# A change to a kernel

A Trainium2 kernel in raw Bass. Each change is traced through the code before it is run; then its result is given, and at the end why.

## The inputs

From the reference program:

~~~python
kernel_name = 'mk_xattn_ffn_d1_seqx_r8_2f834d'
~~~

The reference program's inputs, by name, type and shape:

~~~text
x: float32 [32, 128, 128]
ctx_1024: float32 [32, 128, 128]
L0_xattn_wq_w: float32 [16, 128, 8]
L0_xattn_wq_b: float32 [16, 8]
L0_xattn_wk_w: float32 [16, 128, 8]
L0_xattn_wk_b: float32 [16, 8]
L0_xattn_wv_w: float32 [16, 128, 8]
L0_xattn_wv_b: float32 [16, 8]
L0_xattn_wo_w: float32 [128, 128]
L0_xattn_wo_b: float32 [128]
L0_ffn_norm_w: float32 [128]
L0_ffn_w1: float32 [512, 128]
L0_ffn_w3: float32 [512, 128]
L0_ffn_w2: float32 [128, 512]
L0_ffn_gate_w: float32 [8, 128]
L0_ffn_a1: float32 [8, 16, 128]
L0_ffn_b1: float32 [8, 512, 16]
L0_ffn_a3: float32 [8, 16, 128]
L0_ffn_b3: float32 [8, 512, 16]
L0_ffn_a2: float32 [8, 16, 512]
L0_ffn_b2: float32 [8, 128, 16]
~~~

## The kernel

This version passes the check below. Parts that the changes do not touch are left out, as marked.

~~~python
from contextlib import ExitStack
import concourse.bass as bass
from concourse import mybir
F32 = mybir.dt.float32
F32R = mybir.dt.float32r
BF16 = mybir.dt.bfloat16
U32 = mybir.dt.uint32
ALU = mybir.AluOpType
ACT = mybir.ActivationFunctionType
AX_X = mybir.AxisListType.X
BATCH, SEQ, D = 32, 128, 128
HEADS, DK = 16, 8
FF, EXPERTS, RANK, TOP = 512, 8, 16, 2
ER = EXPERTS * RANK
P = 128
TILES = 4
BLK = TILES * SEQ
BLOCKS = BATCH // TILES
CHUNKS = FF // P
LN_EPS, RMS_EPS = 1e-5, 1e-6
LORA_SCALE = 32.0 / 16.0
STEPS = [(0, 0), (1, 0), (0, 1), (1, 1), (2, 0), (3, 0), (2, 1), (3, 1)]
SILU_RING = 4
TERMS = ((0, 0), (0, 1), (1, 0))
class Signal:
    def __init__(self, sem, per_block):
        self.sem, self.per_block = sem, per_block
    def of(self, block, n=None):
        return block * self.per_block + (self.per_block if n is None else n)
def build_program(nc: bass.Bass, x, ctx_t, wq, wq_b, wkv, wkv_b, wo_t, wo_b, norm_w, gate_t, w1_t, w3_t,
                  w2_t, a1_t, a3_t, a2_t, b1, b3, b2, head_mask, identity, expert_iota, out):
    with ExitStack() as ctx:
        def sb(name, shape, dt=F32):
            return ctx.enter_context(nc.sbuf_tensor(name, shape, dt))
        def psum(name):
            return ctx.enter_context(nc.psum_tensor(name, [P, BLK], F32))
        def sem(name):
            return ctx.enter_context(nc.semaphore(name))
        def signal(name, per_block=1):
            return Signal(sem(name), per_block)
# ... lines 41 to 59 left out
        w13 = [sb("w13_hi", [P, 2, FF], F32R), sb("w13_lo", [P, 2, FF], F32R)]
        a13_raw = sb("a13_raw", [P, 2, ER])
        a13 = [sb("a13_hi", [P, 2, ER], F32R), sb("a13_lo", [P, 2, ER], F32R)]
        b13_raw = sb("b13_raw", [P, 2, FF])
        b13 = [sb("b13_hi", [P, 2, FF], F32R), sb("b13_lo", [P, 2, FF], F32R)]
        w2a2_raw = sb("w2a2_raw", [P, CHUNKS, D + ER])
        w2a2 = [sb("w2a2_hi", [P, CHUNKS, D + ER], F32R), sb("w2a2_lo", [P, CHUNKS, D + ER], F32R)]
        b2_raw = sb("b2_raw", [P, D])
        b2_split = [sb("b2_hi", [P, D], F32R), sb("b2_lo", [P, D], F32R)]
# ... lines 69 to 111 left out
        silu = sb("silu", [P, SILU_RING, BLK])
        act_first = sb("act_first", [P, CHUNKS, BLK])
        act_second = sb("act_second", [P, 2, BLK])
        scaled = sb("scaled", [P, CHUNKS, BLK])
        total = sb("total", [P, CHUNKS, BLK])
        b_split = [sb("b_hi", [P, CHUNKS, BLK], F32R), sb("b_lo", [P, CHUNKS, BLK], F32R)]
        z_split = [sb("z_hi", [P, CHUNKS, BLK], F32R), sb("z_lo", [P, CHUNKS, BLK], F32R)]
        v_parts = sb("v_parts", [P, 2, BLK])
        v = sb("v", [P, BLK])
# ... lines 121 to 124 left out
        h3_ps = [psum("h3_ps0"), psum("h3_ps1")]
        z_ps, b_ps = psum("z_ps"), psum("b_ps")
        even_ps, odd_ps = psum("even_ps"), psum("odd_ps")
        ident_in = sem("ident_in")
# ... lines 129 to 202 left out
        act_done = signal("act_done", len(STEPS))
        scaled_done = signal("scaled_done", CHUNKS)
        total_done = signal("total_done", CHUNKS)
        b_hi_done = signal("b_hi_done", CHUNKS)
        b_lo_done = signal("b_lo_done", CHUNKS)
        z_hi_done = signal("z_hi_done", CHUNKS)
        z_lo_done = signal("z_lo_done", CHUNKS)
        a2z_mm = signal("a2z_mm")
        a2b_mm = signal("a2b_mm")
        v_part_done = signal("v_part_done", 2)
        v_done = signal("v_done")
# ... lines 214 to 220 left out
        def tile4(ap):
            return ap[:].rearrange("p (t d) -> p t d", t=TILES)
        def as_f32(ap):
            return ap.bitcast(F32)
        def all_iterations(eng, iteration):
            iteration(0, tail_too=False, late=True, early=True)
            with eng.Fori(1, BLOCKS - 2) as b:
                iteration(b, tail_too=True, late=True, early=True)
            iteration(BLOCKS - 2, tail_too=True, late=True, early=False)
            iteration(BLOCKS - 1, tail_too=True, late=False, early=False)
        block = ctx.enter_context(nc.Block())
        @block.sync
        def _(sp):
            def load(n):
                sp.wait_ge(xn_done.sem, xn_done.of(n - 1))
                sp.wait_ge(x_bias_done.sem, x_bias_done.of(n - 1))
                sp.dma_start(x_in[:].rearrange("p t d -> p (t d)"), x[:, bass.ds(n * BLK, BLK)]).then_inc(x_loaded.sem, 16)
                sp.wait_ge(kv_mm.sem, kv_mm.of(n - 1))
                sp.dma_start(ctx_in[:], ctx_t[:, bass.ds(n * BLK, BLK)]).then_inc(ctx_loaded.sem, 16)
            def store(n):
                sp.wait_ge(y_done.sem, y_done.of(n))
                sp.dma_start(out[:, bass.ds(n * BLK, BLK)], y[:].rearrange("p t d -> p (t d)")).then_inc(stored.sem, 16)
# ... lines 243 to 251 left out
            sp.dma_start(w2a2_raw[:, :, 0:D], w2_t.rearrange("(c p) d -> p c d", p=P)).then_inc(down_w_in, 16)
            sp.dma_start(w2a2_raw[:, :, D:D + ER], a2_t.rearrange("(c p) e -> p c e", p=P)).then_inc(down_w_in, 16)
            sp.dma_start(b2_raw[:], b2).then_inc(down_w_in, 16)
            def iteration(b, tail_too, late, early):
                if early:
                    load(b + 2)
                if tail_too:
                    store(b - 1)
# ... lines 260 to 262 left out
        QKV_W_IN, ATTN_W_IN, LORA_W_IN, HIDDEN_W_IN, DOWN_W_IN = 4 * 16, 4 * 16, 4 * 16, 4 * 16, 3 * 16
        @block.tensor
        def _(pe):
            def turn(dst, src):
                for t in range(TILES):
                    mm = nc.tensor.transpose(dst[:, t * P:(t + 1) * P], src[:, t, :], ident[:])
                return mm
            def by_tile(dst, stationary, moving):
                for t in range(TILES):
                    mm = nc.tensor.matmul(dst[:, t * P:(t + 1) * P], stationary(t), moving(t), start=True, stop=True)
                return mm
            def early_half(n, even, odd, after_late):
                pe.wait_ge(xn_done.sem, xn_done.of(n))
# ... lines 276 to 280 left out
                pe.wait_ge(ctx_loaded.sem, ctx_loaded.of(n))
                for half, bank in ((0, even), (1, odd)):
                    if half == 1:
                        pe.wait_ge(xn_t_done.sem, xn_t_done.of(n))
# ... lines 285 to 287 left out
                    for j in range(2):
                        t = 2 * half + j
                        mm = nc.tensor.matmul(bank[:, j * 2 * P:(j + 1) * 2 * P], ctx_in[:, t * SEQ:(t + 1) * SEQ],
                                              wkv_sb[:], start=True, stop=True)
                    mm.then_inc(kv_mm.sem, 1)
                    yield
                pe.wait_ge(xn_t_done.sem, xn_t_done.of(n))
                pe.wait_ge(kv_done.sem, kv_done.of(n, 1))
                nc.tensor.matmul(even[:], wq_sb[:], xn_t[:], start=True, stop=True).then_inc(q_mm.sem, 1)
                yield
                pe.wait_ge(kv_done.sem, kv_done.of(n))
# ... lines 299 to 308 left out
            def late_half(n, after_tail=False, after_ratio=False, after_early=False):
# ... lines 310 to 320 left out
                turn(odd_ps, tok).then_inc(tok_t_mm.sem, 1)
                yield
                pe.wait_ge(tok_t_done.sem, tok_t_done.of(n))
                by_tile(even_ps, lambda t: tok_t[:, t * P:(t + 1) * P], lambda t: gate_sb[:]).then_inc(logits_mm.sem, 1)
                yield
                pe.wait_ge(t_hi_done.sem, t_hi_done.of(n))
                pe.wait_ge(t_lo_done.sem, t_lo_done.of(n))
                for s, bank in ((0, odd_ps), (1, even_ps)):
                    if s == 1:
                        pe.wait_ge(logits_done.sem, logits_done.of(n))
                    for i, (w, m) in enumerate(TERMS):
                        mm = nc.tensor.matmul(bank[:], a13[w][:, s, :], t_split[m][:], start=(i == 0), stop=(i == 2))
                    mm.then_inc(u_mm.sem, 1)
                    yield
                for k, bank in ((0, odd_ps), (1, even_ps)):
                    if not after_early:
                        pe.wait_ge(u_hi_done.sem, u_hi_done.of(n, k + 1))
                        pe.wait_ge(u_lo_done.sem, u_lo_done.of(n, k + 1))
                    elif k == 0:
                        pe.wait_ge(kv_done.sem, kv_done.of(n + 1))
                    else:
                        pe.wait_ge(q_t_done.sem, q_t_done.of(n + 1))
                    pe.wait_ge(spread_done.sem, spread_done.of(n, k + 1))
                    by_tile(bank, lambda t: spread[:, k, t].rearrange("p e r -> p (e r)"), lambda t: ident_bf[:])\
                        .then_inc(masks_mm.sem, 1)
                    yield
                pe.wait_ge(wide_ratio_done.sem, wide_ratio_done.of(n))
                pe.wait_ge(masks_done.sem, masks_done.of(n, 1))
                turn(odd_ps, wide_ratio).then_inc(ratio_mm.sem, 1)
                yield
            def hidden(b, n, first):
                c, k = STEPS[n]
                cols = slice(c * P, (c + 1) * P)
                for s, banks, free, done in ((0, h1_ps, silu_done, h1_mm), (1, h3_ps, act_done, h3_mm)):
                    if n >= 2:
                        pe.wait_ge(free.sem, free.of(b, n - 1))
                    elif not first:
                        pe.wait_ge(free.sem, free.of(b - 1, len(STEPS) + n - 1))
                    if k == 0:
                        for i, (w, m) in enumerate(TERMS):
                            nc.tensor.matmul(banks[n % 2][:], w13[w][:, s, cols], t_split[m][:], start=(i == 0),
                                             stop=False, skip_group_check=True)
                    if s == 0 and n == 0:
                        pe.wait_ge(um_first.sem, um_first.of(b))
                    if s == 0 and n == 2:
                        pe.wait_ge(um_diff.sem, um_diff.of(b))
                    for i, (w, m) in enumerate(TERMS):
                        mm = nc.tensor.matmul(banks[n % 2][:], b13[w][:, s, cols], um[k][m][:, s, :], start=False,
                                              stop=(i == 2), skip_group_check=True)
                    mm.then_inc(done.sem, 1)
            def a2_products(b, chunks):
                for bank, cols, split, lo_done, done in ((z_ps, slice(D, D + ER), z_split, z_lo_done, a2z_mm),
                                                         (b_ps, slice(D, D + ER), b_split, b_lo_done, a2b_mm)):
                    for c in chunks:
                        pe.wait_ge(lo_done.sem, lo_done.of(b, c + 1))
                        for i, (w, m) in enumerate(TERMS):
                            mm = nc.tensor.matmul(bank[:], w2a2[w][:, c, cols], split[m][:, c, :],
                                                  start=(c == 0 and i == 0), stop=(c == CHUNKS - 1 and i == 2))
                    if chunks[-1] == CHUNKS - 1:
                        mm.then_inc(done.sem, 1)
            def w2_product(b, c):
                if c == 0:
                    pe.wait_ge(v_part_done.sem, v_part_done.of(b, 1))
                for i, (w, m) in enumerate(TERMS):
                    nc.tensor.matmul(z_ps[:], w2a2[w][:, c, 0:D], z_split[m][:, c, :], start=(c == 0 and i == 0),
                                     stop=False, skip_group_check=True)
            def b2_product(b):
                pe.wait_ge(v_hi_done.sem, v_hi_done.of(b))
                pe.wait_ge(v_lo_done.sem, v_lo_done.of(b))
                for i, (w, m) in enumerate(TERMS):
                    mm = nc.tensor.matmul(z_ps[:], b2_split[w][:], v_split[m][:], start=False, stop=(i == 2),
                                          skip_group_check=True)
                mm.then_inc(o_t_mm.sem, 1)
            def tail(b, after_early=False, after_masks=False):
                pe.wait_ge(o_t_done.sem, o_t_done.of(b))
                if after_early:
                    pe.wait_ge(ktv_done.sem, ktv_done.of(b + 2))
                if after_masks:
                    pe.wait_ge(masks_done.sem, masks_done.of(b + 1))
                for t in range(TILES):
                    mm = nc.tensor.transpose(even_ps[:, t * P:(t + 1) * P], o_t[:, t * P:(t + 1) * P], ident[:])
                mm.then_inc(y_mm.sem, 1)
            def iteration(b, tail_too, late, early):
                first = not tail_too
                late_steps = late_half(b + 1, after_tail=not first, after_ratio=first, after_early=early) \
                    if late else iter(())
                early_steps = early_half(b + 2, even_ps, odd_ps, after_late=True) if early else iter(())
                hidden(b, 0, first)
                if tail_too:
                    tail(b - 1, after_early=late, after_masks=not late)
                hidden(b, 1, first)
                next(late_steps, None)
                hidden(b, 2, first)
                next(late_steps, None)
                hidden(b, 3, first)
                hidden(b, 4, first)
                hidden(b, 5, first)
                next(late_steps, None)
                hidden(b, 6, first)
                next(late_steps, None)
                next(late_steps, None)
                hidden(b, 7, first)
                next(late_steps, None)
                next(early_steps, None)
                a2_products(b, range(CHUNKS - 1))
                next(early_steps, None)
                a2_products(b, range(CHUNKS - 1, CHUNKS))
                next(early_steps, None)
                w2_product(b, 0)
                next(early_steps, None)
                next(late_steps, None)
                w2_product(b, 1)
                next(late_steps, None)
                next(late_steps, None)
                w2_product(b, 2)
                next(early_steps, None)
                w2_product(b, 3)
                next(early_steps, None)
                b2_product(b)
                next(late_steps, None)
                next(early_steps, None)
            pe.wait_ge(ident_in, 16)
            first_early = early_half(0, even_ps, odd_ps, after_late=False)
            second_early = early_half(1, z_ps, b_ps, after_late=False)
            first_late = late_half(0)
            next(first_early)
            pe.wait_ge(qkv_w_in, QKV_W_IN)
            for _ in first_early:
                pass
            next(second_early)
            pe.wait_ge(attn_w_in, ATTN_W_IN)
            next(first_late)
            next(second_early)
            next(second_early)
            next(first_late)
            next(second_early)
            next(second_early)
            next(second_early)
            next(first_late)
            pe.wait_ge(gate_w_ready, 1)
            pe.wait_ge(ident_bf_ready, 1)
            pe.wait_ge(w_lo_ready, 1)
            for _ in first_late:
                pass
            next(second_early, None)
            pe.wait_ge(w_lo_ready, 5)
            all_iterations(pe, iteration)
            pe.wait_ge(y_done.sem, y_done.of(BLOCKS - 2))
            tail(BLOCKS - 1)
        @block.scalar
        def _(sc):
            def early_xn_t(n, odd=odd_ps):
                sc.wait_ge(xn_t_mm.sem, xn_t_mm.of(n))
                nc.scalar.copy(xn_t[:], odd[:]).then_inc(xn_t_done.sem, 1)
            def early_q(n, even=even_ps):
                sc.wait_ge(q_mm.sem, q_mm.of(n))
                nc.scalar.activation(q_t[:], even[:], ACT.Identity, bias=bq_sb[:, 0:1]).then_inc(q_t_done.sem, 1)
            def early_exp(n):
                sc.wait_ge(o_shifted.sem, o_shifted.of(n))
                nc.scalar.activation(e_o[:], e_o[:], ACT.Exp).then_inc(o_exp.sem, 1)
            def late_heads_t(n):
                sc.wait_ge(heads_t_mm.sem, heads_t_mm.of(n))
                nc.scalar.copy(heads_t[:], odd_ps[:]).then_inc(heads_t_done.sem, 1)
            def late_tok_t(n):
                sc.wait_ge(tok_t_mm.sem, tok_t_mm.of(n))
                nc.scalar.copy(tok_t[:], odd_ps[:]).then_inc(tok_t_done.sem, 1)
                nc.scalar.copy(t_split[0][:], odd_ps[:]).then_inc(t_hi_done.sem, 1)
            def late_gap(n):
                sc.wait_ge(gap_done.sem, gap_done.of(n))
                nc.scalar.activation(e_gap[:], gap[:], ACT.Exp).then_inc(e_gap_done.sem, 1)
            def late_u_hi(n, s):
                sc.wait_ge(u_mm.sem, u_mm.of(n, s + 1))
                nc.scalar.copy(u_hi[:, s, :], (odd_ps, even_ps)[s][:]).then_inc(u_hi_done.sem, 1)
            def late_spread(n, k):
                done = (onehot_done, onehot_diff)[k]
                sc.wait_ge(done.sem, done.of(n))
                src = onehot[:, 2 * k].unsqueeze(3).to_broadcast([P, TILES, EXPERTS, RANK])
                nc.scalar.copy(spread[:, k], src).then_inc(spread_done.sem, 1)
            def late_wide_ratio(n):
                sc.wait_ge(e_gap_done.sem, e_gap_done.of(n))
                nc.scalar.copy(wide_ratio[:], e_gap[:].unsqueeze(2).to_broadcast([P, TILES, P]))\
                    .then_inc(wide_ratio_done.sem, 1)
            def late_mask(n, k, first=False):
                sc.wait_ge(masks_mm.sem, masks_mm.of(n, k + 1))
                if not first:
                    sc.wait_ge(v_part_done.sem, v_part_done.of(n - 1, k + 1))
                nc.scalar.copy(masks[:, k, :], (odd_ps, even_ps)[k][:]).then_inc(masks_done.sem, 1)
            def late_ratio(n):
                sc.wait_ge(ratio_mm.sem, ratio_mm.of(n))
                nc.scalar.copy(ratio[:], odd_ps[:]).then_inc(ratio_done.sem, 1)
            def residual(b, first):
                sc.wait_ge(x1_done.sem, x1_done.of(b))
                if not first:
                    sc.wait_ge(y_done.sem, y_done.of(b - 1))
                nc.scalar.copy(res[:], x1[:]).then_inc(res_done.sem, 1)
            def silu_step(b, n):
                sc.wait_ge(h1_mm.sem, h1_mm.of(b, n + 1))
                nc.scalar.activation(silu[:, n % SILU_RING, :], h1_ps[n % 2][:], ACT.Silu).then_inc(silu_done.sem, 1)
            def high(b, c):
                sc.wait_ge(scaled_done.sem, scaled_done.of(b, c + 1))
                nc.scalar.copy(b_split[0][:, c, :], scaled[:, c, :]).then_inc(b_hi_done.sem, 1)
                sc.wait_ge(total_done.sem, total_done.of(b, c + 1))
                nc.scalar.copy(z_split[0][:, c, :], total[:, c, :]).then_inc(z_hi_done.sem, 1)
            def output_t(b):
                sc.wait_ge(o_t_mm.sem, o_t_mm.of(b))
                nc.scalar.copy(o_t[:], z_ps[:]).then_inc(o_t_done.sem, 1)
            def iteration(b, tail_too, late, early):
                if tail_too:
                    output_t(b - 1)
                silu_step(b, 0)
                silu_step(b, 1)
                if late:
                    late_heads_t(b + 1)
                residual(b, first=not tail_too)
# ... lines 535 to 539 left out
                silu_step(b, 5)
                if late:
                    late_tok_t(b + 1)
                silu_step(b, 6)
                if late:
                    late_u_hi(b + 1, 0)
                silu_step(b, 7)
                if late:
                    late_u_hi(b + 1, 1)
                high(b, 2)
                if early:
                    early_xn_t(b + 2)
                high(b, 3)
                if late:
                    late_spread(b + 1, 0)
                    late_spread(b + 1, 1)
                    late_gap(b + 1)
                    late_wide_ratio(b + 1)
                if early:
                    early_q(b + 2)
                sc.wait_ge(v_done.sem, v_done.of(b))
                nc.scalar.copy(v_split[0][:], v[:]).then_inc(v_hi_done.sem, 1)
                if late:
                    late_mask(b + 1, 0)
                    late_mask(b + 1, 1)
                    late_ratio(b + 1)
                if early:
                    early_exp(b + 2)
            sc.dma_start(ctx_in[:], ctx_t[:, 0:BLK]).then_inc(ctx_loaded.sem, 16)
# ... lines 569 to 584 left out
            early_exp(0)
            early_xn_t(1, b_ps)
            late_heads_t(0)
            sc.wait_ge(hidden_w_in, HIDDEN_W_IN)
            nc.scalar.activation(w13[0][:], w13_raw[:], ACT.Identity, scale=nw_sb[:, 0:1]).then_inc(w_hi_ready, 1)
            nc.scalar.activation(b13[0][:], b13_raw[:], ACT.Identity, scale=LORA_SCALE).then_inc(w_hi_ready, 1)
            early_q(1, z_ps)
            sc.wait_ge(down_w_in, DOWN_W_IN)
            nc.scalar.copy(w2a2[0][:], w2a2_raw[:]).then_inc(w_hi_ready, 1)
            nc.scalar.activation(b2_split[0][:], b2_raw[:], ACT.Identity, scale=LORA_SCALE).then_inc(w_hi_ready, 1)
            late_tok_t(0)
# ... lines 596 to 599 left out
            late_gap(0)
            late_mask(0, 0, first=True)
            late_mask(0, 1, first=True)
            late_wide_ratio(0)
            late_ratio(0)
# ... lines 605 to 608 left out
        def _(ve):
            def normalise(dst, src, mean_var, rs, rstd_sig, n, done):
                ve.wait_ge(rstd_sig.sem, rstd_sig.of(n))
                for t in range(TILES):
                    op = nc.vector.tensor_scalar(dst[:, t, :], src[:, t, :], mean_var[:, t, 0:1], rs[:, t:t + 1],
                                                 ALU.subtract, ALU.mult)
                op.then_inc(done.sem, 1)
            def moments(src, st, mean_var, st_sig, mv_sig, n):
                for t in range(TILES):
                    op = nc.vector.bn_stats(st[:, t, :], src[:, t, :])
                op.then_inc(st_sig.sem, 1)
                ve.wait_ge(st_sig.sem, st_sig.of(n))
                nc.vector.memset(carrier[:], 0.0)
                for t in range(TILES):
                    op = nc.vector.bn_aggr(mean_var[:, t, :], st[:, t, :])
                op.then_inc(mv_sig.sem, 1)
            def early_moments(n):
                ve.wait_ge(x_loaded.sem, x_loaded.of(n))
                moments(x_in, stats, mv, stats_done, mv_done, n)
            def early_xn(n):
                normalise(xn, x_in, mv, rstd, rstd_done, n, xn_done)
            def early_kv(n, half, banks=(even_ps, odd_ps)):
                ve.wait_ge(kv_mm.sem, kv_mm.of(n, half + 1))
                nc.vector.tensor_tensor(kv[:, 2 * half:2 * half + 2, :],
                                        banks[half][:].rearrange("p (t d) -> p t d", t=2),
                                        bkv_sb[:].unsqueeze(1).to_broadcast([P, 2, 2 * P]), ALU.add)\
                    .then_inc(kv_done.sem, 1)
            def early_ktv(n, even=even_ps):
                ve.wait_ge(ktv_mm.sem, ktv_mm.of(n))
                nc.vector.tensor_tensor(ktv[:], tile4(even), mask_sb[:].unsqueeze(1).to_broadcast([P, TILES, P]),
                                        ALU.mult).then_inc(ktv_done.sem, 1)
            def early_shift(n, odd=odd_ps, first=False):
                ve.wait_ge(o_mm.sem, o_mm.of(n))
                o = odd[:].rearrange("p (g k) -> p g k", k=DK)
                nc.vector.tensor_reduce(top_o[:], o, AX_X, ALU.max).then_inc(top_o_done.sem, 1)
                ve.wait_ge(top_o_done.sem, top_o_done.of(n))
                if not first:
                    ve.wait_ge(heads_done.sem, heads_done.of(n - 1))
                nc.vector.tensor_tensor(e_o[:], o, top_o[:].unsqueeze(2).to_broadcast([P, TILES * HEADS, DK]),
                                        ALU.subtract).then_inc(o_shifted.sem, 1)
            def late_sum(n):
                ve.wait_ge(o_exp.sem, o_exp.of(n))
                nc.vector.tensor_reduce(sum_o[:], e_o[:], AX_X, ALU.add).then_inc(sum_o_done.sem, 1)
                ve.wait_ge(sum_o_done.sem, sum_o_done.of(n))
                nc.vector.reciprocal(rec_o[:], sum_o[:]).then_inc(rec_o_done.sem, 1)
            def late_x1(n, first=False):
                ve.wait_ge(wo_mm.sem, wo_mm.of(n))
                ve.wait_ge(x_bias_done.sem, x_bias_done.of(n))
                if not first:
                    ve.wait_ge(res_done.sem, res_done.of(n - 1))
                nc.vector.tensor_tensor(x1[:], tile4(even_ps), x_bias[:], ALU.add).then_inc(x1_done.sem, 1)
                ve.wait_ge(x1_done.sem, x1_done.of(n))
                moments(x1, stats2, mv2, stats2_done, mv2_done, n)
            def late_tok(n):
                normalise(tok, x1, mv2, rstd2, rstd2_done, n, tok_done)
            def late_t_lo(n):
                ve.wait_ge(tok_t_done.sem, tok_t_done.of(n))
                ve.wait_ge(t_hi_done.sem, t_hi_done.of(n))
                nc.vector.tensor_tensor(t_split[1][:], tok_t[:], as_f32(t_split[0][:]), ALU.subtract)\
                    .then_inc(t_lo_done.sem, 1)
            def late_gate(n):
                ve.wait_ge(logits_mm.sem, logits_mm.of(n))
                nc.vector.tensor_copy(logits[:], tile4(even_ps)[:, :, 0:EXPERTS]).then_inc(logits_done.sem, 1)
                ve.wait_ge(logits_done.sem, logits_done.of(n))
                nc.vector.memset(carrier[:], 0.0)
                for t in range(TILES):
                    op = nc.vector.max(top_l[:, t, :], logits[:, t, :])
                op.then_inc(top_l_done.sem, 1)
                ve.wait_ge(top_l_done.sem, top_l_done.of(n))
                nc.vector.tensor_tensor(gap[:], top_l[:, :, 1], top_l[:, :, 0], ALU.subtract).then_inc(gap_done.sem, 1)
                for t in range(TILES):
                    op = nc.vector.max_index(top_i[:, t, :], top_l[:, t, :], logits[:, t, :])
                op.then_inc(top_i_done.sem, 1)
                ve.wait_ge(top_i_done.sem, top_i_done.of(n))
                for k in range(TOP):
                    op = nc.vector.tensor_tensor(onehot[:, k], iota_sb[:].unsqueeze(1).to_broadcast([P, TILES, EXPERTS]),
                                                 top_i[:, :, k:k + 1].to_broadcast([P, TILES, EXPERTS]), ALU.is_equal)
                op.then_inc(onehot_done.sem, 1)
                ve.wait_ge(onehot_done.sem, onehot_done.of(n))
                nc.vector.tensor_tensor(onehot[:, 2], onehot[:, 1], onehot[:, 0], ALU.subtract)\
                    .then_inc(onehot_diff.sem, 1)
            def late_weight(n):
                ve.wait_ge(e_gap_done.sem, e_gap_done.of(n))
                nc.vector.tensor_scalar(den[:], e_gap[:], 1.0, None, ALU.add).then_inc(den_done.sem, 1)
                ve.wait_ge(den_done.sem, den_done.of(n))
                nc.vector.reciprocal(w_new[:], den[:]).then_inc(w0_done.sem, 1)
            def late_u_lo(n, s):
                ve.wait_ge(u_hi_done.sem, u_hi_done.of(n, s + 1))
                nc.vector.tensor_tensor(u_lo[:, s, :], (odd_ps, even_ps)[s][:], as_f32(u_hi[:, s, :]), ALU.subtract)\
                    .then_inc(u_lo_done.sem, 1)
            def late_um_first(n):
                ve.wait_ge(masks_done.sem, masks_done.of(n, 1))
                ve.wait_ge(u_lo_done.sem, u_lo_done.of(n))
                mask = masks[:, 0:1, :].to_broadcast([P, 2, BLK])
                nc.vector.tensor_tensor(um[0][0][:], as_f32(u_hi[:]), mask, ALU.mult)
                nc.vector.tensor_tensor(um[0][1][:], as_f32(u_lo[:]), mask, ALU.mult).then_inc(um_first.sem, 1)
            def hand_over(b, first):
                ve.wait_ge(w0_done.sem, w0_done.of(b))
                if not first:
                    ve.wait_ge(y_done.sem, y_done.of(b - 1))
                nc.vector.tensor_copy(w_use[:], w_new[:]).then_inc(handed_over.sem, 1)
            def act_step(b, n):
                c, k = STEPS[n]
                ve.wait_ge(silu_done.sem, silu_done.of(b, n + 1))
                ve.wait_ge(h3_mm.sem, h3_mm.of(b, n + 1))
                dst = act_first[:, c, :] if k == 0 else act_second[:, c % 2, :]
                nc.vector.tensor_tensor(dst, silu[:, n % SILU_RING, :], h3_ps[n % 2][:], ALU.mult)\
                    .then_inc(act_done.sem, 1)
            def total_step(b, c):
                ve.wait_ge(scaled_done.sem, scaled_done.of(b, c + 1))
                nc.vector.tensor_tensor(total[:, c, :], act_first[:, c, :], scaled[:, c, :], ALU.add)\
                    .then_inc(total_done.sem, 1)
            def total_low(b, c):
                ve.wait_ge(z_hi_done.sem, z_hi_done.of(b, c + 1))
                nc.vector.tensor_tensor(z_split[1][:, c, :], total[:, c, :], as_f32(z_split[0][:, c, :]), ALU.subtract)\
                    .then_inc(z_lo_done.sem, 1)
            def v_part(b, k):
                done = (a2z_mm, a2b_mm)[k]
                ve.wait_ge(done.sem, done.of(b))
                nc.vector.tensor_tensor(v_parts[:, k, :], (z_ps, b_ps)[k][:], masks[:, k, :], ALU.mult)\
                    .then_inc(v_part_done.sem, 1)
            def v_sum(b):
                ve.wait_ge(v_part_done.sem, v_part_done.of(b))
                nc.vector.tensor_tensor(v[:], v_parts[:, 0, :], v_parts[:, 1, :], ALU.add).then_inc(v_done.sem, 1)
            def v_low(b):
                ve.wait_ge(v_hi_done.sem, v_hi_done.of(b))
                nc.vector.tensor_tensor(v_split[1][:], v[:], as_f32(v_split[0][:]), ALU.subtract)\
                    .then_inc(v_lo_done.sem, 1)
            def finish(b):
                ve.wait_ge(y_mm.sem, y_mm.of(b))
                ve.wait_ge(res_done.sem, res_done.of(b))
                ve.wait_ge(handed_over.sem, handed_over.of(b))
                ve.wait_ge(stored.sem, stored.of(b))
                for t in range(TILES):
                    op = nc.vector.scalar_tensor_tensor(out=y[:, t, :], in0=even_ps[:, t * P:(t + 1) * P],
                                                        scalar=w_use[:, t:t + 1], in1=res[:, t, :], op0=ALU.mult,
                                                        op1=ALU.add)
                op.then_inc(y_done.sem, 1)
            def iteration(b, tail_too, late, early):
                act_step(b, 0)
                if late:
                    late_sum(b + 1)
                if tail_too:
                    finish(b - 1)
                hand_over(b, first=not tail_too)
                act_step(b, 1)
                act_step(b, 2)
                if late:
                    late_x1(b + 1)
                act_step(b, 3)
                total_step(b, 0)
                if late:
                    late_tok(b + 1)
                total_step(b, 1)
                total_low(b, 0)
                act_step(b, 4)
                total_low(b, 1)
                if early:
                    early_moments(b + 2)
                act_step(b, 5)
                if late:
                    late_t_lo(b + 1)
                if early:
                    early_xn(b + 2)
                act_step(b, 6)
                if late:
                    late_gate(b + 1)
                    late_u_lo(b + 1, 0)
                act_step(b, 7)
                total_step(b, 2)
                if late:
                    late_u_lo(b + 1, 1)
                total_low(b, 2)
                total_step(b, 3)
                if early:
                    early_kv(b + 2, 0)
                total_low(b, 3)
                if late:
                    late_weight(b + 1)
                v_part(b, 0)
                v_part(b, 1)
                v_sum(b)
                if early:
                    early_kv(b + 2, 1)
                v_low(b)
                if late:
                    late_um_first(b + 1)
                if early:
                    early_ktv(b + 2)
                    early_shift(b + 2)
            nc.vector.memset(gate_sb[:], 0.0).then_inc(gate_zero, 1)
            nc.vector.memset(y[:], 0.0).then_inc(stored.sem, stored.per_block)
            early_moments(0)
            early_xn(0)
            ve.wait_ge(ident_in, 16)
            nc.vector.tensor_copy(ident_bf[:], ident[:]).then_inc(ident_bf_ready, 1)
            ve.wait_ge(lora_w_in, LORA_W_IN)
            nc.vector.tensor_scalar(nw_sb[:], nw_raw[:], (1.0 + RMS_EPS) ** -0.5, None, ALU.mult).then_inc(nw_ready, 1)
            ve.wait_ge(gate_zero, 1)
            ve.wait_ge(nw_ready, 1)
            nc.vector.tensor_scalar(gate_sb[:, 0:EXPERTS], gate_raw[:], nw_sb[:, 0:1], None, ALU.mult)\
                .then_inc(gate_w_ready, 1)
            ve.wait_ge(qkv_w_in, QKV_W_IN)
            early_kv(0, 0)
            early_kv(0, 1)
            ve.wait_ge(attn_w_in, ATTN_W_IN)
            early_ktv(0)
            early_shift(0, first=True)
            def low(i, split, raw, scale):
                ve.wait_ge(w_hi_ready, i + 1)
                if scale is None:
                    op = nc.vector.tensor_tensor(split[1][:], raw[:], as_f32(split[0][:]), ALU.subtract)
                else:
                    op = nc.vector.scalar_tensor_tensor(out=split[1][:], in0=raw[:], scalar=scale,
                                                        in1=as_f32(split[0][:]), op0=ALU.mult, op1=ALU.subtract)
                op.then_inc(w_lo_ready, 1)
            early_moments(1)
            late_sum(0)
            early_xn(1)
            low(0, a13, a13_raw, nw_sb[:, 0:1])
            early_kv(1, 0, (z_ps, b_ps))
            late_x1(0, first=True)
            early_kv(1, 1, (z_ps, b_ps))
            low(1, w13, w13_raw, nw_sb[:, 0:1])
            late_tok(0)
            early_ktv(1, z_ps)
            low(2, b13, b13_raw, LORA_SCALE)
            late_t_lo(0)
            late_gate(0)
            late_u_lo(0, 0)
            late_u_lo(0, 1)
            late_um_first(0)
            late_weight(0)
            low(3, w2a2, w2a2_raw, None)
            low(4, b2_split, b2_raw, LORA_SCALE)
            early_shift(1, b_ps)
            all_iterations(ve, iteration)
            finish(BLOCKS - 1)
        @block.gpsimd
        def _(pool):
            def inverse_root(src, var_out, rs, mv_sig, var_sig, rstd_sig, n, eps):
                pool.wait_ge(mv_sig.sem, mv_sig.of(n))
                nc.gpsimd.tensor_tensor(var_out[:], src[:, :, 1], eps[:], ALU.add).then_inc(var_sig.sem, 1)
                pool.wait_ge(var_sig.sem, var_sig.of(n))
                nc.gpsimd.tensor_tensor(rs[:], var_out[:], minus_half[:], ALU.pow).then_inc(rstd_sig.sem, 1)
            def early_rstd(n):
                inverse_root(mv, var_eps, rstd, mv_done, var_done, rstd_done, n, eps_ln)
            def early_bias(n, first=False):
                pool.wait_ge(x_loaded.sem, x_loaded.of(n))
                if not first:
                    pool.wait_ge(x1_done.sem, x1_done.of(n - 1))
                nc.gpsimd.tensor_tensor(x_bias[:], x_in[:], bo_sb[:].unsqueeze(1).to_broadcast([P, TILES, D]), ALU.add)\
                    .then_inc(x_bias_done.sem, 1)
            def late_heads(n):
                pool.wait_ge(rec_o_done.sem, rec_o_done.of(n))
                nc.gpsimd.tensor_tensor(heads[:].rearrange("p t (h k) -> p (t h) k", k=DK), e_o[:],
                                        rec_o[:].unsqueeze(2).to_broadcast([P, TILES * HEADS, DK]), ALU.mult)\
                    .then_inc(heads_done.sem, 1)
            def late_rstd(n):
                inverse_root(mv2, var_eps2, rstd2, mv2_done, var2_done, rstd2_done, n, eps_rms)
            def late_um_diff(n):
                pool.wait_ge(masks_done.sem, masks_done.of(n))
                pool.wait_ge(u_lo_done.sem, u_lo_done.of(n))
                mask = masks[:, 1:2, :].to_broadcast([P, 2, BLK])
                nc.gpsimd.tensor_tensor(um[1][0][:], as_f32(u_hi[:]), mask, ALU.mult)
                nc.gpsimd.tensor_tensor(um[1][1][:], as_f32(u_lo[:]), mask, ALU.mult).then_inc(um_diff.sem, 1)
            def scale_step(b, c):
                if c == 0:
                    pool.wait_ge(ratio_done.sem, ratio_done.of(b))
                n = STEPS.index((c, 1))
                pool.wait_ge(act_done.sem, act_done.of(b, n + 1))
                nc.gpsimd.tensor_tensor(scaled[:, c, :], act_second[:, c % 2, :], ratio[:], ALU.mult)\
                    .then_inc(scaled_done.sem, 1)
            def scaled_low(b, c):
                pool.wait_ge(b_hi_done.sem, b_hi_done.of(b, c + 1))
                nc.gpsimd.tensor_tensor(b_split[1][:, c, :], scaled[:, c, :], as_f32(b_split[0][:, c, :]), ALU.subtract)\
                    .then_inc(b_lo_done.sem, 1)
            def iteration(b, tail_too, late, early):
                if late:
                    late_heads(b + 1)
                scale_step(b, 0)
                if late:
                    late_rstd(b + 1)
                scale_step(b, 1)
                scaled_low(b, 0)
                scaled_low(b, 1)
                if early:
                    early_rstd(b + 2)
                    early_bias(b + 2)
# ... lines 898 to 900 left out
                scaled_low(b, 3)
                if late:
                    late_um_diff(b + 1)
            nc.gpsimd.memset(eps_ln[:], LN_EPS)
# ... lines 905 to 908 left out
            pool.wait_ge(attn_w_in, ATTN_W_IN)
            early_bias(0, first=True)
            early_rstd(1)
            late_heads(0)
# ... lines 913 to 916 left out
_OUT = "out_dram"
def kernel(**inputs):
# ... lines 919 to 923 left out
    def heads_side_by_side(w):
        return w.transpose(1, 0, 2).reshape(D, HEADS * DK)
    arrays = {
# ... lines 927 to 936 left out
        "w1_t": ff("w1").T, "w3_t": ff("w3").T, "w2_t": ff("w2").T,
        "a1_t": ff("a1").reshape(ER, D).T, "a3_t": ff("a3").reshape(ER, D).T,
        "a2_t": ff("a2").reshape(ER, FF).T,
        "b1": ff("b1").transpose(0, 2, 1).reshape(ER, FF), "b3": ff("b3").transpose(0, 2, 1).reshape(ER, FF),
        "b2": ff("b2").transpose(0, 2, 1).reshape(ER, D),
        "head_mask": np.kron(np.eye(HEADS), np.ones((DK, DK))).astype(np.float32) * np.float32(DK ** -0.5),
        "identity": np.eye(P, dtype=np.float32),
# ... lines 944 to 947 left out
    for name, value in arrays.items():
        value = np.ascontiguousarray(value)
        feed[f"in_{name}_dram"] = value
        args.append(nc.dram_tensor(f"in_{name}_dram", value.shape, mybir.dt.from_np(value.dtype), kind="ExternalInput").ap())
    args.append(nc.dram_tensor(_OUT, (SEQ, BATCH * D), F32, kind="ExternalOutput").ap())
# ... lines 953 to 956 left out
~~~

## The check

Each version is built for the chip and then run in the instruction-level simulator with its race detector on. The run must end, and the outputs must be finite and agree with the reference within bounds. A version can fail by a data race, a semaphore race, a deadlock, NaN or inf, wrong values, a read of memory that it has not written, or a refusal by the build. The simulator fills memory that was never written with NaN and refuses most reads of bytes that still belong to an earlier tile. The race detector takes semaphore waits and drains, with what follows from them, as order. Queue order serves between TensorE's matmuls and transposes, except in the row-tile case below; on another engine it does not order a compute instruction's write after an earlier compute instruction's read, whatever the distance. It also counts as data races, when nothing orders them, two engines on one PSUM bank and 32-partition quadrant, reads included; two matmuls from different row tiles of one tiling mode into one bank and quadrant; and two Pool instructions in which different Q7 cores both read or both write the same 16 partitions, the cores being counted from each operand's start partition. A wait on an engine's compute instruction covers its earlier compute instructions. Most reads of SBUF or PSUM bytes last written under another tensor's name are refused, padding included.

## Change 1, to the kernel above

~~~diff
--- before.py
+++ after.py
@@ -368,15 +368,14 @@
                         mm = nc.tensor.matmul(banks[n % 2][:], b13[w][:, s, cols], um[k][m][:, s, :], start=False,
                                               stop=(i == 2), skip_group_check=True)
                     mm.then_inc(done.sem, 1)
-            def a2_products(b, chunks):
-                for bank, cols, split, lo_done, done in ((z_ps, slice(D, D + ER), z_split, z_lo_done, a2z_mm),
-                                                         (b_ps, slice(D, D + ER), b_split, b_lo_done, a2b_mm)):
-                    for c in chunks:
-                        pe.wait_ge(lo_done.sem, lo_done.of(b, c + 1))
-                        for i, (w, m) in enumerate(TERMS):
-                            mm = nc.tensor.matmul(bank[:], w2a2[w][:, c, cols], split[m][:, c, :],
-                                                  start=(c == 0 and i == 0), stop=(c == CHUNKS - 1 and i == 2))
-                    if chunks[-1] == CHUNKS - 1:
+            def a2_product(b, c):
+                for bank, split, lo_done, done in ((z_ps, z_split, z_lo_done, a2z_mm), (b_ps, b_split, b_lo_done, a2b_mm)):
+                    pe.wait_ge(lo_done.sem, lo_done.of(b, c + 1))
+                    for i, (w, m) in enumerate(TERMS):
+                        mm = nc.tensor.matmul(bank[:], w2a2[w][:, c, D:D + ER], split[m][:, c, :],
+                                              start=(c == 0 and i == 0), stop=(c == CHUNKS - 1 and i == 2),
+                                              skip_group_check=True)
+                    if c == CHUNKS - 1:
                         mm.then_inc(done.sem, 1)
             def w2_product(b, c):
                 if c == 0:
@@ -421,19 +420,21 @@
                 next(late_steps, None)
                 hidden(b, 7, first)
                 next(late_steps, None)
+                a2_product(b, 0)
+                a2_product(b, 1)
                 next(early_steps, None)
-                a2_products(b, range(CHUNKS - 1))
                 next(early_steps, None)
-                a2_products(b, range(CHUNKS - 1, CHUNKS))
+                a2_product(b, 2)
                 next(early_steps, None)
-                w2_product(b, 0)
                 next(early_steps, None)
-                next(late_steps, None)
-                w2_product(b, 1)
+                a2_product(b, 3)
                 next(late_steps, None)
                 next(late_steps, None)
+                next(late_steps, None)
+                w2_product(b, 0)
+                w2_product(b, 1)
+                next(early_steps, None)
                 w2_product(b, 2)
-                next(early_steps, None)
                 w2_product(b, 3)
                 next(early_steps, None)
                 b2_product(b)
@@ -666,9 +667,10 @@
                 ve.wait_ge(t_hi_done.sem, t_hi_done.of(n))
                 nc.vector.tensor_tensor(t_split[1][:], tok_t[:], as_f32(t_split[0][:]), ALU.subtract)\
                     .then_inc(t_lo_done.sem, 1)
-            def late_gate(n):
+            def late_logits(n):
                 ve.wait_ge(logits_mm.sem, logits_mm.of(n))
                 nc.vector.tensor_copy(logits[:], tile4(even_ps)[:, :, 0:EXPERTS]).then_inc(logits_done.sem, 1)
+            def late_gate(n):
                 ve.wait_ge(logits_done.sem, logits_done.of(n))
                 nc.vector.memset(carrier[:], 0.0)
                 for t in range(TILES):
@@ -748,10 +750,10 @@
                 act_step(b, 0)
                 if late:
                     late_sum(b + 1)
+                act_step(b, 1)
                 if tail_too:
                     finish(b - 1)
                 hand_over(b, first=not tail_too)
-                act_step(b, 1)
                 act_step(b, 2)
                 if late:
                     late_x1(b + 1)
@@ -763,33 +765,35 @@
                 total_low(b, 0)
                 act_step(b, 4)
                 total_low(b, 1)
+                if late:
+                    late_t_lo(b + 1)
+                act_step(b, 5)
                 if early:
                     early_moments(b + 2)
-                act_step(b, 5)
-                if late:
-                    late_t_lo(b + 1)
+                act_step(b, 6)
+                if late:
+                    late_logits(b + 1)
+                act_step(b, 7)
+                total_step(b, 2)
                 if early:
                     early_xn(b + 2)
-                act_step(b, 6)
-                if late:
+                if late:
+                    late_u_lo(b + 1, 0)
+                total_step(b, 3)
+                total_low(b, 2)
+                if late:
+                    late_u_lo(b + 1, 1)
                     late_gate(b + 1)
-                    late_u_lo(b + 1, 0)
-                act_step(b, 7)
-                total_step(b, 2)
-                if late:
-                    late_u_lo(b + 1, 1)
-                total_low(b, 2)
-                total_step(b, 3)
+                total_low(b, 3)
                 if early:
                     early_kv(b + 2, 0)
-                total_low(b, 3)
                 if late:
                     late_weight(b + 1)
+                if early:
+                    early_kv(b + 2, 1)
                 v_part(b, 0)
                 v_part(b, 1)
                 v_sum(b)
-                if early:
-                    early_kv(b + 2, 1)
                 v_low(b)
                 if late:
                     late_um_first(b + 1)
@@ -834,6 +838,7 @@
             early_ktv(1, z_ps)
             low(2, b13, b13_raw, LORA_SCALE)
             late_t_lo(0)
+            late_logits(0)
             late_gate(0)
             late_u_lo(0, 0)
             late_u_lo(0, 1)
~~~

### Trace

1. Hunks in diff order.
- `a2_product(b, c)` replaces `a2_products(b, chunks)`: one chunk, z then b, with `skip_group_check=True`. Banks `z_ps`, `b_ps`; signals `a2z_mm`, `a2b_mm`.
- The TensorE iteration interleaves a2, w2, early and late pieces differently.
- `late_gate` is split into `late_logits` (`logits`, `logits_done`) and the rest.
- Vector iteration: `act_step(b, 1)` goes before `finish(b - 1)`.
- Vector iteration: `late_t_lo`, `early_moments`, `early_xn`, `late_logits`, `late_u_lo`, `late_gate`, `total_step(b, 3)` and `early_kv` move.
- Vector prologue: `late_logits(0)` goes before `late_gate(0)`.

2. Accumulation. For c=0 the calls are z (start at i=0, then two adding), then b the same; c=3 ends both with `stop` at i=2. Could one `start` clear the other's bits? Each `psum(name)` is [P, 512] F32, 2 KiB per partition, one bank each. The Trainium skill's PSUM page says a first matmul clears bits only in its own bank and the quadrants written, so the interleaved groups stay apart. TensorE pieces put in between write `even_ps` or `odd_ps`. `if c == CHUNKS - 1: mm.then_inc(done.sem, 1)` gives one increment per block per signal, matching `of(b)`.

3. Reuse of `z_ps` and `b_ps`. At b=0 the last readers are `early_ktv(1, z_ps)` and `early_shift(1, b_ps)` on VectorE. `a2_product(0, 0)` waits first on `z_lo_done` 1, made by `total_low(0, 0)` later on VectorE, so both reads are covered before either bank is written. For b≥1, `z_ps` was read by `output_t(b - 1)`, and `tail` waits `o_t_done`; `b_ps` was read by `v_part(b-1, 1)`, covered by the same z_lo wait. `w2_product(b, 0)` still waits `v_part_done.of(b, 1)` before overwriting z.

4. Generator order. Old: late, early×4, late×3, early×2, late, early after hidden 7. New: late, early×4, late×3, early×2, late, early. It is identical, so the sequence of uses of `even_ps` and `odd_ps` on TensorE is unchanged; only the waits of a2 and w2 between them move.

5. Did a moved wait order a bank? Formerly three a2 chunks stood before the second early piece (kv half 0 into `even_ps`), and `z_lo_done.of(b, 3)` came after `late_u_lo(b+1, 1)` on VectorE, which reads `even_ps`. Now only chunks 0 and 1 precede it, and their z_lo does not cover that read. The early-half waits, lines 276 to 280 and 285 to 287, are left out, with an `after_late` parameter whose use is not printed. No fault can be read from the printed lines. The first early piece, on `odd_ps`, had no a2 ahead of it in the old order, and `early_xn` was before `late_u_lo(…, 0)` there as here, so its guard did not rest on the moved waits.

6. `act_step(b, 1)` before `finish(b - 1)`. Does act 1 need finish? It waits `silu_done` and `h3_mm` value 2, from `hidden(b, 1)`, issued after `tail(b-1)`; tail waits o_t and ktv, not y. Did act 1's increment guard `even_ps` against the wo product? Of the act steps `hidden(b, 2)` waits only for `act_done.of(b, 1)`, which is act 0, so that guard never came from act 1. The waits of `late_half` there are left out. `w_use`: `hand_over` still waits `y_done.of(b - 1)`.

7. `late_t_lo(b+1)` before act 5. It overwrites `t_split[1]`, read by hidden steps 0, 1, 4, 5. It waits `tok_t_done`, whose ACT copy waits `tok_t_mm`, a transpose issued after `hidden(b, 5)`; TensorE completes in order. Is there a cycle? `hidden(b, 5)` needs `act_done` 4 (act 3), ACT needs silu 5, and neither needs act 5. No cycle.

8. `early_moments` after act 5 and `early_xn` after act 7. Pool's `early_rstd` waits `mv_done`, produced before act 6, so `scaled` chunk 2 and `total_step(b, 2)` can follow. `early_xn` waits `rstd_done`. Overwriting `mv` and `stats` follows the former block's `early_xn` through `xn_done`, TensorE and the `kv_mm` wait of `early_kv`.

9. Split gate. `late_logits` waits `logits_mm`, and `u` half 1 on TensorE waits `logits_done`, available after act 6, before `late_u_lo(…, 1)` needs it. Overwriting `logits` while the earlier block's `max_index` reads it: the earlier `late_gate` waited `top_i_done`. Writing `gap` and `onehot` after ACT reads: the earlier `late_weight` waited `e_gap_done`, which comes after both spreads on ACT. The `carrier` memset follows the `logits_done` wait, covering earlier memsets. Closed.

10. Middle stretch, for deadlock. Vector: act 7, total 2, xn, u_lo 0, total 3, low 2, u_lo 1, gate, low 3, kv 0, weight, kv 1, v parts. Total 3 needs `scaled_done` 4 from Pool; the only partner there could be `b_hi` from `high(b, 2)`, made ahead of its wait for total 2. Low 2 needs `high(b, 2)`, after `late_u_hi(…, 1)`, fed by u half 1. ACT's `early_xn_t` needs early piece 1, which needs xn. `high(b, 3)` needs total 3. The spreads need the gate, already issued before low 3 and weight. `early_kv(…, 1)` needs kv half 1, issued before `a2_product(b, 3)`. No cycle.

11. End stretch. TensorE: a2 chunk 3, masks 0, masks 1, ratio, w2 0. Mask 0 waits `kv_done.of(n + 1)`, now reached before `v_part`; mask 1 waits `q_t_done`, from ACT's `early_q`, before its `v_done` wait. Ratio waits `masks_done.of(n, 1)`: ACT writes it after `v_done`, which needs a2 chunk 3 only, not w2. w2 and b2 then follow `v_lo`. Closed.

12. Edge trips. At BLOCKS-2 there is no early half, and masks wait `u_hi_done` and `u_lo_done`, both issued earlier. At BLOCKS-1 only a2, w2 and b2 remain on TensorE after hidden 7. `act_second` slot 0 is rewritten at act 6 after `total_step(b, 0)` waited `scaled_done`; slot 1 likewise. The prologue has the same instruction order as before.

13. Weighing. The riskiest new access is kv half 0 into `even_ps`, whose ordering after `late_u_lo(…, 1)` would rest on left-out lines. Among printed ones it is `t_split[1]`, closed by the `tok_t_done` wait. No fault is found; the forecast is that the version passes.

Verdict before the run: it passes the check (chance of passing: 86 in 100).

### Result

The version passed the check.

## Why change 1 passed

A near version deadlocked:

~~~text
DeadlockException: Deadlock detected!
simulate(): machine quiescent with 61 timeline(s) still parked — deadlock:
  core 0 I-1165: parked on SemWait { wait: SyncWait { sync_type: semaphore, id: 165, ant_name: Some("u_mm"), wait_mode: sem_ge_imm, wait_value: Some(4), wait_reg: None }, receive_overhead_ns: 8 }
  core 0 I-1643: parked on SemWait { wait: SyncWait { sync_type: semaphore, id: 180, ant_name: Some("z_hi_done"), wait_mode: sem_ge_imm, wait_value: Some(3), wait_reg: None }, receive_overhead_ns: 7 }
[cut]
~~~

From that version to this one:

~~~diff
--- before.py
+++ after.py
@@ -668,7 +668,8 @@
                 nc.vector.tensor_tensor(t_split[1][:], tok_t[:], as_f32(t_split[0][:]), ALU.subtract)\
                     .then_inc(t_lo_done.sem, 1)
-            def late_gate(n):
+            def late_logits(n):
                 ve.wait_ge(logits_mm.sem, logits_mm.of(n))
                 nc.vector.tensor_copy(logits[:], tile4(even_ps)[:, :, 0:EXPERTS]).then_inc(logits_done.sem, 1)
+            def late_gate(n):
                 ve.wait_ge(logits_done.sem, logits_done.of(n))
                 nc.vector.memset(carrier[:], 0.0)
@@ -771,4 +772,6 @@
                     early_moments(b + 2)
                 act_step(b, 6)
+                if late:
+                    late_logits(b + 1)
                 act_step(b, 7)
                 total_step(b, 2)
@@ -836,4 +839,5 @@
             low(2, b13, b13_raw, LORA_SCALE)
             late_t_lo(0)
+            late_logits(0)
             late_gate(0)
             late_u_lo(0, 0)
~~~

The change could most easily have broken at the logits copy. On TensorE, u half 1 runs `pe.wait_ge(logits_done.sem, logits_done.of(n))`. ACT's `late_u_hi(b + 1, 1)` waits for its `u_mm`, and `high(b, 2)` comes later on ACT. VectorE's `total_low(b, 2)` waits for the `z_hi_done` made there. `late_gate(b + 1)` stands after that on VectorE, so the copy that increments `logits_done` cannot stay inside it.

`late_logits(b + 1)`, between `act_step(b, 6)` and `act_step(b, 7)`, makes the increment before VectorE reaches `total_low(b, 2)`. The rest of the gate can come late, because the spreads follow `high(b, 3)` on ACT.

The near version kept the copy in `late_gate`. Its message fits the resulting cycle at b = 0. `u_mm` at 4 is `u_mm.of(1, 2)` = 1·2 + 2, ACT's wait in `late_u_hi(1, 1)`. `z_hi_done` at 3 is `of(0, 3)`, VectorE's wait in `total_low(0, 2)`. The third member, TensorE waiting for `logits_done.of(1)` = 2, is likely: the cut message does not print it.

The code's own waits and each engine's in-order issue decide the case; the message shows two of the parked waits.

On a chip. No chip run of this version is shown, and a pass in the simulator leaves that open.

The trace in hindsight. The forecast was right. Step 9 decided it: `u` half 1 waits `logits_done`, "available after act 6". Step 10 adds the other arm, low 2 after `late_u_hi(…, 1)`, though neither step joins them as the cycle that the split prevents, and step 13 names kv half 0 into `even_ps` and, among the printed accesses, `t_split[1]` instead. One clause is false: step 11 has w2 follow `v_lo`, but `w2_product` itself waits only for `v_part_done`, and only `b2_product` waits for `v_lo_done`. The verdict does not rest on it. The generator order in step 4 recounts the same.

Step 5 rested on left-out waits of `early_half`, step 7 on the left-out yields that put the `tok` transpose third, and step 10 on left-out Pool lines. The pass settles these doubts for this check only.

To carry over. When a block of work is moved later on one engine, check each signal it increments: if another engine needs that signal before it can release a wait now standing ahead of the block, that increment must stay early.
